# A change to a kernel

A Trainium2 kernel in raw Bass. Each change is traced through the code before it is run; then its result is given, and at the end why.

## The inputs

The reference program's inputs, by name, type and shape:

~~~text
x: float32 [16, 128, 256]
ctx_2048: float32 [16, 128, 256]
g_xattn: float32 [2]
g_ffn: float32 [2]
L0_xattn_time_decay: float32 [256]
L0_xattn_time_first: float32 [256]
L0_ffn_W_q: float32 [256, 128]
L0_ffn_keys: float32 [2, 64, 64]
L0_ffn_down_embed: float32 [512, 256]
L0_ffn_up_embed: float32 [512, 256]
L0_ffn_gate_w: float32 [256, 1024]
L0_ffn_up_w: float32 [256, 1024]
L0_ffn_down_w: float32 [1024, 256]
L1_xattn_Wq: float32 [256, 256]
L1_xattn_Wg: float32 [256, 256]
L1_xattn_bg: float32 [256]
L1_xattn_Wkv: float32 [512, 256]
L1_xattn_Wo: float32 [256, 256]
L1_ffn_expert_bias: float32 [8]
L1_ffn_gate_w: float32 [8, 256]
L1_ffn_w1: float32 [8, 128, 256]
L1_ffn_w2: float32 [8, 256, 128]
L1_ffn_w3: float32 [8, 128, 256]
L1_ffn_sw1: float32 [128, 256]
L1_ffn_sw2: float32 [256, 128]
L1_ffn_sw3: float32 [128, 256]
~~~

## The kernel

This version passes the check below. Parts that the changes do not touch are left out, as marked.

~~~python
from contextlib import ExitStack
import concourse.bass as bass
from concourse import mybir
ALU = mybir.AluOpType
ACT = mybir.ActivationFunctionType
F32 = mybir.dt.float32
F32R = mybir.dt.float32r
BF16 = mybir.dt.bfloat16
U32 = mybir.dt.uint32
AX_X = mybir.AxisListType.X
P = 128
NSEQ = 16
D = 256
C = D // P
GT = 4
GN = GT * P
NG = NSEQ // GT
NK = 64
TOPK = 8
NEXP = 512
EC = NEXP // P
HEADS = 16
HD = D // HEADS
HC = HEADS // C
KVW = P + HC
IC = 1024 // P
NE = 8
LN_EPS = 1e-5
Z_EPS = 1e-6
U_LEAST = -60.0
LOWEST = -3.0e38
BANKS = 6
FIRST_MAINS = 3
GROUPS = [range(FIRST_MAINS), range(FIRST_MAINS, NG)]
TILES = NG * GT
MOST_TILES = FIRST_MAINS * GT
def most_blocks(tiles):
    return (2 * P * tiles + NE * (P - 1)) // P
GROUP_BLOCKS = [most_blocks(len(mains) * GT) for mains in GROUPS]
GROUP_PAIRS = [(n + 1) // 2 for n in GROUP_BLOCKS]
PAIRS = sum(GROUP_PAIRS)
SENDS = 8
LATER = KVW + TOPK * TOPK + (3 + C) * NE + TOPK + C * P + 4 * NK + NE * TILES + MOST_TILES + max(GROUP_BLOCKS) + P
BG_ROW = 32
PAD = P + 1
MAIN_FIRST = [0, 8, 4, 12]
MLP_UNITS = IC + EC
LAG = 3
RING = LAG + 1
UP = 2 * D
PEER_UP = D
UPS = IC * UP + EC * PEER_UP
def block_cols(w):
    return PEER_UP if w >= IC else UP
def block_at(w):
    return min(w, IC) * UP + max(w - IC, 0) * PEER_UP
def pair_of(n):
    return (0, n) if n < GROUP_PAIRS[0] else (1, n - GROUP_PAIRS[0])
def pair_blocks(n):
    grp, i = pair_of(n)
    return min(2, GROUP_BLOCKS[grp] - 2 * i)
def steps(text):
    out = []
    for item in text.split(","):
        kind, g, *which = item.split()
        out += [(kind, int(g), int(part)) for part in which]
    return out
START = """wkv_in 0 0 1, wkv_in 1 0, setup 0 0, wkv_in 1 1, split 0 0, wkv_in 0 2, wkv_out 0 0, wkv_in 1 2,
# ... lines 69 to 73 left out
PLAN = {
# ... lines 75 to 132 left out
LAST = """mlp_out 3 0, attn_in 3 0, send 0 2 3 4, shared 0 0 1, attn_in 3 1, send 0 5 6, attn_in 3 2,
    attn 3 0 1 2 3, send 0 7 8, attn 3 4 5 6 7, send 0 9 10 11, load 0 0 1, shared 1 0 1, attn 3 8, shared 2 0 1, attn 3 9 10,
    moe_in 3 0, blk 0 0, moe_in 3 1, blk 0 1 2, moe_in 3 2, blk 0 3, moe 3 0 1, blk 0 4, place 1 0 1,
    send 1 12 13 14 15, blk 0 5 6 7 8 9 10 11 12 13 14 15 16 17 18, fetch 0 0 1, blk 0 19 20, gather 0 0, fetch 0 2,
    blk 0 21 22, gather 0 1, fetch 0 3, blk 0 23 24, gather 0 2, fetch 0 4, blk 0 25 26, gather 0 3, fetch 0 5,
    shared 3 0 1, gather 0 4, fetch 1 6, gather 0 5, fetch 1 7, gather 1 6 7"""
SCHED = steps(START)
for f in range(NG):
    for part in range(1, MLP_UNITS + 2):
# ... lines 142 to 146 left out
        if part in PLAN[("mlp", f)]:
            SCHED += steps(PLAN[("mlp", f)][part])
SCHED += steps(LAST)
APPLY = {"wkv_in": 1, "route_in": 1, "attn_in": 1, "moe_in": 1, "mlp_in": 0}
TRANSPOSE = {kind: part + 1 for kind, part in APPLY.items()}
XN_ORDER = {s[:2]: n for n, s in enumerate(s for s in SCHED if APPLY.get(s[0]) == s[2])}
SPLIT_ORDER = {s: n for n, s in enumerate(s for s in XN_ORDER if s[0] == "mlp_in")}
STATS_ORDER = {s[:2]: n for n, s in enumerate(s for s in SCHED if s[0] in APPLY and s[0] != "mlp_in" and s[2] == 0)}
ALL_UNITS = [("mlp", f, u) for f in range(NG) for u in range(MLP_UNITS)]
ROUTE_TURN = {s[1]: n for n, s in enumerate(s for s in SCHED if s[0] == "route" and s[2] == 2)}
HID_TURN = {s: n + 1 for n, s in enumerate(s for s in ALL_UNITS if s[2] >= IC)}
def prep_seqs(g):
    return [2 * g, 2 * g + 1, 2 * g + 8, 2 * g + 9]
def main_seqs(f):
    return [MAIN_FIRST[f] + t for t in range(GT)]
def build(nc, io):
    with ExitStack() as ctx:
        def sb(name, shape, dt=F32):
            return ctx.enter_context(nc.sbuf_tensor(name, shape, dt))
        def sem(name):
            return ctx.enter_context(nc.semaphore(name))
        ring = [ctx.enter_context(nc.psum_tensor(f"ring{k}", [P, GN], F32)) for k in range(BANKS)]
        acc = [ctx.enter_context(nc.psum_tensor(f"acc{k}", [P, 2, D], F32)) for k in range(2)]
        x_nat = sb("x_nat", [P, NSEQ, D])
# ... lines 171 to 177 left out
        later = sb("later", [P, LATER])
        at = [0]
        def const(width):
            at[0] += width
            return later[:, at[0] - width:at[0]]
# ... lines 183 to 190 left out
        full_at = const(MOST_TILES)
        block_no = const(max(GROUP_BLOCKS))
        earlier = const(P)
        wq0 = const(C * P).rearrange("p (c m) -> p c m", c=C)
        keys_bd = const(4 * NK).rearrange("p (a m) -> p a m", a=2)
        key_iota = sb("key_iota", [P, NK, TOPK], BF16)
        rank_w = sb("rank_w", [P, TOPK], BF16)
# ... lines 198 to 218 left out
        rstd = sb("rstd", [P, 2, GT])
        v_t = [sb(f"v_t{c}", [P, GN]) for c in range(C)]
        main_a = [sb(f"main_a{c}", [P, 2, GT * PAD]) for c in range(C)]
        main_b = [sb(f"main_b{c}", [P, 2, GN]) for c in range(C)]
        logits_of = [sb(f"logits{k}", [P, 2 * GT, NK]) for k in range(2)]
        top_v = sb("top_v", [P, 8, TOPK])
        top_i = sb("top_i", [P, 8, TOPK], U32)
# ... lines 226 to 236 left out
        k_r = [sb(f"k_r{k}", [P, D]) for k in range(2)]
# ... lines 238 to 244 left out
        q_f = sb("q_f", [P, C, GN])
        gate_s = sb("gate_s", [P, 2, 2 * D])
# ... lines 247 to 264 left out
        row_bias = sb("row_bias", [P, TILES, 2])
        slots = sb("slots", [P, TILES, 2], U32)
        block_e = sb("block_e", [P, 2, max(GROUP_BLOCKS)], U32)
        counts = sb("counts", [P, 3, NE])
        ones = sb("ones", [P, P])
        row_data = sb("row_data", [BG_ROW + 1, GN], F32R)
        bg_h = row_data[BG_ROW:, 0:D].unsqueeze(1)
        bg_l = row_data[BG_ROW:, D:].unsqueeze(1)
        row_sel = sb("row_sel", [BG_ROW + 1, NE], F32R)
        one = row_sel[BG_ROW:, 0:1]
        stage = [sb(f"stage{k}", [P, UP]) for k in range(2)]
        up_l = sb("up_l", [P, UPS], F32R)
        with nc.sbuf_tensor("up_h", [P, UPS], F32R) as up_h:
            pass
        up_e = sb("up_e", [P, UPS])
        w_down = sb("w_down", [P, MLP_UNITS, D])
        x_rows, y_rows = ([nc.dram_tensor(f"{name}_rows{grp}", (n * P, D), F32, kind="Internal").ap()
                           for grp, n in enumerate(GROUP_BLOCKS)] for name in "xy")
        w_shared = stage[0][:, :].rearrange("p (a m) -> p a m", m=P)
        w_shared_down = stage[1][:, 0:D]
        zeros = k_r[0][:, :]
        hid_shared = [kv_sum[:, MAIN_FIRST[g]:MAIN_FIRST[g] + 2, :].rearrange("p b m -> p (b m)")[:, 0:GN]
                      for g in range(NG)]
        free_words = kv_sum[:, MAIN_FIRST[0] + 2:MAIN_FIRST[0] + GT, :].rearrange("p b m -> p (b m)")
        to_send = [main_a[k % 2][:, :, :].rearrange("p s n -> p (s n)")[:, k // 2 * D:(k // 2 + 1) * D]
                   for k in range(SENDS)]
        x_blocks = [main_b[k % 2][:, k // 2, :].rearrange("p (j d) -> p j d", j=2) for k in range(4)]
        x_block_t = [act_s[k][:, :].rearrange("p (c n) -> p c n", c=C) for k in range(2)]
        y_blocks = [act_s[2 + k] for k in range(2)]
        hid_blocks = [rows[:, :, :].rearrange("p r n -> p (r n)") for rows in (pairs, pair_rep)]
        hid_block_t = [pair_d[:, :, :].rearrange("p r n -> p (r n)"), k_r[1][:, :]]
        y_fetched = [q_f, gate_s]
        bank_full = [sem(f"bank_full{k}") for k in range(BANKS)]
        bank_free = [sem(f"bank_free{k}") for k in range(BANKS)]
        small_loaded = sem("small_loaded")
# ... lines 300 to 335 left out
        rows_cleared = sem("rows_cleared")
        row_sent = [sem(f"row_sent{k}") for k in range(SENDS)]
        blocks_loaded = [sem(f"blocks_loaded{k}") for k in range(4)]
        block_tanh = sem("block_tanh")
        y_stored = [sem(f"y_stored{k}") for k in range(2)]
        y_back = [sem(f"y_back{k}") for k in range(2)]
        y_added = sem("y_added")
        zeros_ready = sem("zeros_ready")
# ... lines 344 to 353 left out
        def block_source(w):
            return io["w_mlp"][w] if w < IC else io["w_peer"][w - IC]
        place = {}
        last_xt_read = {}
        def full(eng, key):
            k, n = place[key]
            eng.wait_ge(bank_full[k], n)
            return ring[k]
        def freed(eng, key):
            k, n = place[key]
            eng.wait_ge(bank_free[k], n)
        def weigh_values(eng, g, c):
            ee_a, ee_b, v = ee_a_of[g], ee_b_of[g], v_of[g]
            eng.wait_ge(ctx_loaded[g], 16 * C)
            freed(eng, (("wkv_in", g), "T", c))
            eng.tensor_tensor(ee_b[c][:, 0, :], ee_b[c][:, 1, :], v[c][:, :], ALU.mult)
            va = ee_a[c][:, :, :].rearrange("p s (t j) -> p s t j", t=GT)[:, :, :, 1:]
            return eng.tensor_tensor(va[:, 0], va[:, 1], v[c][:, :].rearrange("p (t j) -> p t j", t=GT), ALU.mult)
        def free_sem(key):
            return bank_free[place[key][0]]
        def unit_of(f, u):
            return f * MLP_UNITS + u
        def hidden_made(eng, n):
            kind, f, u = ALL_UNITS[n]
            if ALL_UNITS[n] in HID_TURN:
                eng.wait_ge(hid_ready, HID_TURN[ALL_UNITS[n]])
            else:
                freed(eng, ((kind, f), "B", u))
        def sent(eng, grp):
            for k in range(SENDS):
                done = sum(1 for g in range(GROUPS[grp][-1] + 1) for n in range(2 * GT) if (g * 2 * GT + n) % SENDS == k)
                eng.wait_ge(row_sent[k], 16 * done)
        def stored(eng, grp):
            done = sum(GROUP_PAIRS[:grp + 1])
            for k in range(2):
                eng.wait_ge(y_stored[k], 16 * ((done - k + 1) // 2))
        def xt_wait(eng, n):
            if n > 0:
                k, turn = place[last_xt_read[n - 1]]
                eng.wait_ge(bank_full[k], turn)
        key_iota_f = act_s[3][:, :]
        bg_f = act_s[0][BG_ROW:BG_ROW + 1, 0:D].unsqueeze(1)
# ... lines 396 to 399 left out
        def _(pe):
            uses = [0]
            def open_bank(key):
                k, n = uses[0] % BANKS, uses[0] // BANKS + 1
                uses[0] += 1
                place[key] = (k, n)
                if n > 1:
                    pe.wait_ge(bank_free[k], n - 1)
                return ring[k]
            def close_bank(key, last):
                last.then_inc(bank_full[place[key][0]], 1)
            def transpose_xn(step):
                n = XN_ORDER[step]
                pe.wait_ge(xn_ready, n + 1)
                for c in range(C):
                    key = (step, "T", c)
                    bank = open_bank(key)
                    for t in range(GT):
                        last = pe.transpose(bank[:, t * P:(t + 1) * P], xn[n % 2][:, t, c * P:(c + 1) * P], ident)
                    close_bank(key, last)
            def three_pass(out, wh, wl, xh, xl, first, final):
                pe.matmul(out, wl, xh, start=first, stop=False, skip_group_check=True)
                pe.matmul(out, wh, xl, start=False, stop=False, skip_group_check=True)
                return pe.matmul(out, wh, xh, start=False, stop=final, skip_group_check=True)
            def block_up(step, name, u, place_of):
                key = (step, name, u)
                bank = open_bank(key)
                first = block_at(u)
                for c in range(C):
                    cols = slice(first + place_of(c) * P, first + (place_of(c) + 1) * P)
                    last = three_pass(bank[:, :], up_h[:, cols], up_l[:, cols], xt_h[:, c, :], xt_l[:, c, :],
                                      c == 0, c == C - 1)
                close_bank(key, last)
                return key
            def down(f, u):
                n = unit_of(f, u)
                if u == 0 and f > 0:
                    pe.wait_ge(acc_free, 2 * f)
                hidden_made(pe, n)
                final = u == MLP_UNITS - 1
                for t in range(GT):
                    tok = slice(t * P, (t + 1) * P)
                    last = pe.matmul(acc[t // 2][:, t % 2, :], act_s[n % RING][:, tok], w_down[:, u, :],
                                     start=u == 0 and t % 2 == 0, stop=final, skip_group_check=True)
                last.then_inc(down_done, 1)
            def shared_down(g):
                pe.wait_ge(acc_free, 2 * (NG + g))
                pe.wait_ge(shared_ready, g + 1)
                for t in range(GT):
                    last = pe.matmul(acc[t // 2][:, t % 2, :], hid_shared[g][:, t * P:(t + 1) * P], w_shared_down,
                                     start=t % 2 == 0, stop=True, skip_group_check=True)
                last.then_inc(down_done, 1)
            def transpose_blocks(n):
                pe.wait_ge(blocks_loaded[n % 4], 16 * (n // 4 + 1))
                key = (("blk", n), "T")
                bank = open_bank(key)
                for c in range(C):
                    for j in range(pair_blocks(n)):
                        last = pe.transpose(bank[:, (c * 2 + j) * P:(c * 2 + j + 1) * P],
                                            x_blocks[n % 4][:, j, c * P:(c + 1) * P], ident)
                close_bank(key, last)
            def block_expert(n, j):
                grp, i = pair_of(n)
                return pe.value_load(block_e[0:1, grp, 2 * i + j:2 * i + j + 1], min_val=0, max_val=NE - 1)
            def block_ups(n, experts):
                freed(pe, (("blk", n), "T"))
                key = (("blk", n), "U")
                bank = open_bank(key)
                for j, e in enumerate(experts):
                    for c in range(C):
                        last = pe.matmul(bank[:, j * 2 * P:(j + 1) * 2 * P], x_block_t[n % 2][:, c, j * P:(j + 1) * P],
                                         up_e[:, bass.ds(e * UP + c * 2 * P, 2 * P)], start=c == 0, stop=c == C - 1)
                close_bank(key, last)
            def transpose_hidden(n):
                freed(pe, (("blk", n), "U"))
                key = (("blk", n), "H")
                bank = open_bank(key)
                for j in range(pair_blocks(n)):
                    last = pe.transpose(bank[:, j * P:(j + 1) * P], hid_blocks[n % 2][:, j * P:(j + 1) * P], ident)
                close_bank(key, last)
            def block_downs(n, experts):
                freed(pe, (("blk", n), "H"))
                key = (("blk", n), "D")
                bank = open_bank(key)
                for j, e in enumerate(experts):
                    last = pe.matmul(bank[:, j * D:(j + 1) * D], hid_block_t[n % 2][:, j * P:(j + 1) * P],
                                     w_down[:, bass.ds(e, 1), :].rearrange("p u d -> p (u d)"), start=True, stop=True)
                close_bank(key, last)
            def spread(step, name, k):
                key = (step, name)
                bank = open_bank(key)
                pe.matmul(bank[:, :], sel_exps[:, k, :], exps_t_l[:, :], start=True, stop=False)
                last = pe.matmul(bank[:, :], sel_exps[:, k, :], exps_t_h[:, :], start=False, stop=True)
                close_bank(key, last)
# ... lines 494 to 496 left out
            def once(name, sem, n):
                if name not in first_use:
                    first_use.add(name)
                    pe.wait_ge(sem, n)
# ... lines 501 to 710 left out
        def _(act):
            def split_high(w):
                first, cols = block_at(w), block_cols(w)
                act.wait_ge(stage_loaded[w % 2], 32 * (w // 2 + 1))
                act.activation(up_h[:, first:first + cols], stage[w % 2][:, 0:cols], ACT.Copy).then_inc(wsplit_h, 1)
            def cast_consts():
                act.wait_ge(later_loaded, 16)
                act.wait_ge(sel_loaded, 64)
                act.activation(key_iota[:, :, :].rearrange("p a b -> p (a b)"), key_iota_f, ACT.Copy)
                act.activation(rank_w[:, :], rank_f, ACT.Copy)
                act.activation(row_sel[:, :], row_sel_f[0:BG_ROW + 1, :], ACT.Copy)
                act.activation(bg_h, bg_f, ACT.Copy)
                act.activation(identb[:, :], ident, ACT.Copy)
                act.activation(sel_picks[:, :, :].rearrange("k c p -> k (c p)"), sel_picks_f, ACT.Copy)
                act.activation(sel_exps[:, :, :].rearrange("k c p -> k (c p)"), sel_exps_f,
                               ACT.Copy).then_inc(casts_ready, 1)
# ... lines 727 to 731 left out
            for kind, g, part in SCHED:
                step = (kind, g)
                ee_a, ee_b = ee_a_of[g], ee_b_of[g]
                if kind == "wkv_in" and part == 2:
# ... lines 736 to 739 left out
                    for c in range(C):
                        bank = full(act, (step, "T", c))
                        act.activation(ee_b[c][:, 1, :], bank[:, :], ACT.Exp, bias=bias_b[:, c:c + 1])
                        act.activation(ee_a[c][:, 1, :].rearrange("p (t s) -> p t s", t=GT)[:, :, 1:],
                                       bank[:, :].rearrange("p (t s) -> p t s", t=GT), ACT.Exp,
                                       bias=bias_a[:, c:c + 1]).then_inc(free_sem((step, "T", c)), 1)
                elif kind == "kv" and part < GT:
                    t = part
# ... lines 748 to 754 left out
                    act.activation(v_x[n % 2][:, :, 0:P], bank[:, D:].rearrange("p (c m) -> p c m", c=C),
                                   ACT.Copy).then_inc(free_sem((step, "K", t)), 1)
                elif kind == "split":
                    split_high(part)
                elif kind == "casts" and part == 0:
                    cast_consts()
                elif kind == "route_in" and part == 2:
                    for c in range(C):
                        bank = full(act, (step, "T", c))
                        act.activation(ee_b[c][:, 1, :], bank[:, :], ACT.Copy).then_inc(free_sem((step, "T", c)), 1)
                elif kind == "route" and part == 0:
                    bank = full(act, (step, "Q"))
                    if g > 1:
                        act.wait_ge(routes_ready, ROUTE_TURN[0 if g == 2 else 2] + 1)
                    act.activation(logits_of[g == 1][:, :, :].rearrange("p a b -> p (a b)"), bank[:, :], ACT.Copy).then_inc(free_sem((step, "Q")), 1)
                elif kind == "route" and part == 1:
                    bank = full(act, (step, "R"))
                    act.activation(logits_of[g == 1][:, :, :].rearrange("p a b -> p (a b)"), bank[:, :],
                                   ACT.Copy).then_inc(free_sem((step, "R")), 1)
                elif kind == "route" and part == 4:
                    act.wait_ge(diff_ready, ROUTE_TURN[g] + 1)
                    act.activation(pair_d[:, :, :], pair_d[:, :, :], ACT.Exp)
                    act.activation(exps[:, g, :, 0:TOPK + NK], exps[:, g, :, 0:TOPK + NK], ACT.Exp).then_inc(exp_ready, 1)
                elif kind == "mlp_in" and part == 2:
                    xt_wait(act, SPLIT_ORDER[step])
                    for c in range(C):
                        bank = full(act, (step, "T", c))
                        act.activation(xt_h[:, c, :], bank[:, :], ACT.Copy).then_inc(high_ready, 1)
                elif kind in ("attn_in", "moe_in") and part == 2:
                    for c in range(C):
                        bank = full(act, (step, "T", c))
                        act.activation(xt_f[:, c, :], bank[:, :], ACT.Copy).then_inc(free_sem((step, "T", c)), 1)
                elif kind == "attn" and part < 2:
                    c = part
# ... lines 789 to 798 left out
                elif kind == "attn" and part == 8:
                    for c in range(C):
                        bank = full(act, (step, "T", c))
                        act.activation(er_s[:, c, :], bank[:, :], ACT.Copy).then_inc(free_sem((step, "T", c)), 1)
                elif kind == "moe" and part == 0:
                    bank = full(act, (step, "S"))
                    act.activation(s_e[:, :, :], bank[:, 0:GT * NE].rearrange("p (t e) -> p t e", t=GT), ACT.Exp,
                                   scale=-1.0).then_inc(free_sem((step, "S")), 1)
                elif kind == "peer_in":
                    bank = full(act, (("peer_in", g), "PT"))
                    act.activation(picks_t[:, :], bank[0:TOPK + NK, 0:GN // 2].bitcast(BF16),
                                   ACT.Copy).then_inc(free_sem((("peer_in", g), "PT")), 1)
                    bank = full(act, (("peer_in", g), "ET"))
                    act.activation(exps_t_h[:, :], bank[0:TOPK + NK + 1, :], ACT.Copy).then_inc(exps_high, 1)
                elif kind == "mlp":
                    u = part - 1
                    if u < MLP_UNITS:
# ... lines 816 to 822 left out
                        if u == IC:
                            hidden_made(act, n - 1)
                            bank = full(act, (step, "EY"))
                            act.activation(host_s[:, 0, :], bank[:, :], ACT.Copy).then_inc(free_sem((step, "EY")), 1)
                elif kind == "moe":
                    bank = full(act, (step, "A"))
                    act.activation(hid_shared[g], bank[:, :], ACT.Tanh, scale=0.5).then_inc(shared_tanh, 1)
                elif kind == "send":
# ... lines 831 to 834 left out
                    for k in range(2):
                        n = 2 * t + k
                        if n >= SENDS:
                            act.wait_ge(row_sent[n % SENDS], 16 * (n // SENDS))
                        act.activation(to_send[n % SENDS], x_nat[:, b, :], ACT.Identity, bias=row_bias[:, t, k:k + 1],
                                       scale=row_scale[:, t, k:k + 1]).then_inc(rows_scaled, 1)
                elif kind == "blk":
                    n = part
                    if n < PAIRS:
# ... lines 844 to 848 left out
                        act.activation(x_block_t[n % 2][:, :, 0:wide],
                                       bank[:, :].rearrange("p (c n) -> p c n", c=C)[:, :, 0:wide],
                                       ACT.Copy).then_inc(free_sem(key), 1)
                    if 1 <= n <= PAIRS:
                        bank = full(act, (("blk", n - 1), "U"))
# ... lines 854 to 859 left out
                    if 2 <= n <= PAIRS + 1:
# ... lines 861 to 864 left out
                        wide = pair_blocks(n - 2) * P
                        act.activation(hid_block_t[n % 2][:, 0:wide], bank[:, 0:wide], ACT.Copy).then_inc(free_sem(key), 1)
                    if n >= 3:
                        key = (("blk", n - 3), "D")
                        bank = full(act, key)
                        if n >= 5:
                            act.wait_ge(y_stored[(n - 3) % 2], 16 * ((n - 3) // 2))
                        wide = pair_blocks(n - 3) * D
                        act.activation(y_blocks[(n - 3) % 2][:, 0:wide], bank[:, 0:wide], ACT.Copy,
                                       scale=gates[:, 3:4]).then_inc(free_sem(key), 1)
        @block.vector
        def _(dve):
            links = [0]
            def link(ins):
                links[0] += 1
                ins.then_inc(dve_link, 1)
                dve.wait_ge(dve_link, links[0])
            def free(key, ins):
                ins.then_inc(free_sem(key), 1)
                freed(dve, key)
# ... lines 885 to 919 left out
            def residual(out, bank, gate):
                return dve.scalar_tensor_tensor(out, bank, gates[:, gate:gate + 1], out, ALU.mult, ALU.add)
            for kind, g, part in SCHED:
# ... lines 923 to 1202 left out
                                      ALU.min).then_inc(slots_ready, 1)
                    dve.wait_ge(slots_ready, g + 1)
                elif kind == "blk":
                    n = part - 1
                    if 0 <= n < PAIRS:
                        wide = pair_blocks(n)
                        bank = full(dve, (("blk", n), "U"))
# ... lines 1210 to 1212 left out
                        link(dve.scalar_tensor_tensor(a, a, 1.0, both[:, :, 0, :], ALU.add, ALU.mult))
                        dve.tensor_tensor(a, both[:, :, 1, :], a, ALU.mult).then_inc(free_sem((("blk", n), "U")), 1)
                elif kind == "gather":
                    q = part
                    b = main_seqs(q // 2)[2 * (q % 2)]
                    out = x_nat[:, b:b + 2, :].rearrange("p t d -> p (t d)")
                    dve.wait_ge(y_back[q % 2], 64 * (q // 2 + 1))
                    link(dve.tensor_tensor(out, out, y_fetched[q % 2][:, 0, :], ALU.add))
                    dve.tensor_tensor(out, out, y_fetched[q % 2][:, 1, :], ALU.add).then_inc(y_added, 1)
        @block.gpsimd
        def _(pool):
            def split_low(w):
                first, cols = block_at(w), block_cols(w)
                low = up_l[:, first:first + cols]
                pool.wait_ge(wsplit_h, w + 1)
                pool.tensor_tensor(low, stage[w % 2][:, 0:cols], up_h[:, first:first + cols].bitcast(F32),
                                   ALU.subtract).then_inc(wsplit_l, 1)
# ... lines 1230 to 1237 left out
            last.then_inc(pool_setup, 1)
            pool.wait_ge(pool_setup, 1)
            for kind, g, part in SCHED:
                step = (kind, g)
                ee_a, ee_b, v = ee_a_of[g], ee_b_of[g], v_of[g]
                if step in STATS_ORDER and part == 0:
                    n = STATS_ORDER[step]
                    pool.wait_ge(var_ready, n + 1)
                    pool.tensor_tensor(rstd[:, n % 2, :], var_eps[:, n % 2, :], minus_half[:, :],
                                       ALU.pow).then_inc(rstd_ready, 1)
                elif kind == "wkv_in" and part == 2:
                    for c in range(g == 0, C):
                        weigh_values(pool, g, c).then_inc(ev_ready, 1)
                elif kind == "wkv_out" and part == 1:
                    for c in range(C):
                        past = ee_a[c][:, 0, :].rearrange("p (t j) -> p t j", t=GT)[:, :, 0:P]
                        own = ee_b[c][:, 0, :].rearrange("p (t j) -> p t j", t=GT)
                        pool.wait_ge(scanned, C * g + c + 1)
                        pool.tensor_tensor(own, past, own, ALU.add).then_inc(past_added, 1)
                elif kind == "wkv_out" and part in (3, 5):
                    c = part // 2 - 1
                    pool.wait_ge(past_added, C * g + c + 1)
                    pool.wait_ge(recip_ready, C * g + c + 1)
                    pool.tensor_tensor(ee_b[c][:, 0, :], ee_b[c][:, 0, :], ee_b[c][:, 1, :],
                                       ALU.mult).then_inc(y_ready, 1)
                elif kind == "split":
                    split_low(part)
                elif kind == "clear":
                    pool.wait_ge(k_ready, NSEQ)
                    pool.memset(zeros, 0.0).then_inc(zeros_ready, 1)
                elif kind == "send":
                    t = part
                    pool.wait_ge(slots_ready, g + 1)
                    pool.wait_ge(rows_cleared, 32)
                    for k in range(2):
                        n = 2 * t + k
                        pool.wait_ge(rows_scaled, n + 1)
                        pool.indirect_dma_start(x_rows[g], bass.IndirectOffsetOnAxis(ap=slots[:, t, k:k + 1], axis=0),
                                                to_send[n % SENDS], None).then_inc(row_sent[n % SENDS], 16)
                elif kind == "fetch":
                    q = part
                    stored(pool, g)
                    if q >= 2:
                        pool.wait_ge(y_added, q - 1)
                    for h in range(2):
                        for k in range(2):
                            pool.indirect_dma_start(
                                y_fetched[q % 2][:, k, h * D:(h + 1) * D], None, y_rows[g],
                                bass.IndirectOffsetOnAxis(ap=slots[:, 2 * q + h, k:k + 1], axis=0)).then_inc(y_back[q % 2], 16)
        @block.sync
        def _(sp):
            def load_x(g):
                for p in range(2):
                    b = prep_seqs(g)[2 * p]
                    sp.dma_start(x_nat[:, b:b + 2, :],
                                 io["x"][b:b + 2].rearrange("b p d -> p b d")).then_inc(x_loaded[g], 16)
            def load_block(w):
                if w >= MLP_UNITS:
                    return
                if w >= 2:
                    sp.wait_ge(wsplit_l, w - 1)
                cols = block_cols(w)
                sp.dma_start(stage[w % 2][:, 0:cols], block_source(w)[:, 0:cols]).then_inc(stage_loaded[w % 2], 16)
                sp.dma_start(w_down[:, w, :], block_source(w)[:, cols:]).then_inc(stage_loaded[w % 2], 16)
            def load_ctx(g):
                for c in range(C):
                    sp.dma_start(v_of[g][c][:, :], io["ctx_t"][g, :, c, :]).then_inc(ctx_loaded[g], 16)
            def load_pair(n):
                if n >= PAIRS:
                    return
                grp, i = pair_of(n)
                sent(sp, grp)
                if n >= 4:
                    full(sp, (("blk", n - 4), "T"))
                wide = pair_blocks(n)
                sp.dma_start(x_blocks[n % 4][:, 0:wide, :],
                             x_rows[grp][i * 2 * P:(i * 2 + wide) * P].rearrange("(j p) d -> p j d", p=P)).then_inc(
                    blocks_loaded[n % 4], 16)
            load_x(0)
# ... lines 1317 to 1328 left out
            for kind, g, part in SCHED:
# ... lines 1330 to 1346 left out
                elif kind == "clear":
                    sp.wait_ge(zeros_ready, 1)
                    for grp, n in enumerate(GROUP_BLOCKS):
                        sp.dma_start(x_rows[grp].rearrange("(p n) d -> p n d", p=P),
                                     zeros.unsqueeze(1).broadcast_to([P, n, D])).then_inc(rows_cleared, 16)
                    sp.wait_ge(wsplit_l, MLP_UNITS)
                    sp.dma_start(stage[0][:, :], io["w_moe"][0][:, 0:UP]).then_inc(shared_loaded, 16)
                    sp.dma_start(w_shared_down, io["w_moe"][0][:, UP:]).then_inc(shared_loaded, 16)
# ... lines 1355 to 1360 left out
                    load_pair(part)
                elif kind == "blk":
                    load_pair(part + 2)
                    if part >= 3:
                        n = part - 3
                        grp, i = pair_of(n)
                        freed(sp, (("blk", n), "D"))
                        wide = pair_blocks(n)
                        sp.dma_start(y_rows[grp][i * 2 * P:(i * 2 + wide) * P].rearrange("(j p) d -> p j d", p=P),
                                     y_blocks[n % 2][:, 0:wide * D].rearrange("p (j d) -> p j d", j=wide)).then_inc(
                            y_stored[n % 2], 16)
                elif kind == "gather":
                    sp.wait_ge(y_added, part + 1)
                    b = main_seqs(part // 2)[2 * (part % 2)]
                    sp.dma_start(io["out"][b:b + 2].rearrange("b p d -> p b d"),
                                 x_nat[:, b:b + 2, :]).then_inc(out_stored, 16)
                    stores += 1
            sp.wait_ge(out_stored, 16 * stores)
def kernel(**inputs):
# ... lines 1380 to 1383 left out
    def chunked(w):
        return np.ascontiguousarray(w.reshape(-1, P, w.shape[-1]).transpose(1, 0, 2))
    def blocks(ups, down):
        up = np.stack(ups).reshape(len(ups), C, P, -1, P).transpose(3, 2, 1, 0, 4)
        return np.concatenate([up.reshape(-1, P, C * len(ups) * P), down.reshape(-1, P, D)], 2)
    def everywhere(v):
        return np.ascontiguousarray(np.broadcast_to(v, (P,) + v.shape))
# ... lines 1391 to 1412 left out
    arrays = {
# ... lines 1414 to 1418 left out
        "later": np.concatenate([
            mask.astype(f32), everywhere(np.repeat(np.arange(TOPK, dtype=f32), TOPK)),
            everywhere(np.arange(NE, dtype=f32)), everywhere(a["L1_ffn_expert_bias"]),
            everywhere(TOPK - np.arange(TOPK, dtype=f32)), score_rows, chunked(a["L1_ffn_gate_w"].T).reshape(P, -1),
            *(everywhere(np.tile(np.minimum(np.arange(GT * len(mains), dtype=f32), 1), NE)) for mains in GROUPS),
            everywhere(P * np.arange(MOST_TILES, dtype=f32)), everywhere(np.arange(max(GROUP_BLOCKS), dtype=f32)),
            np.triu(np.ones((P, P), f32), 1),
            chunked(a["L0_ffn_W_q"]).reshape(P, -1),
            keys_bd.reshape(P, -1)], 1),
        "key_iota": everywhere(np.repeat(np.arange(NK, dtype=f32), TOPK)),
# ... lines 1429 to 1440 left out
    for name, v in arrays.items():
        v = np.ascontiguousarray(v)
        feeds[f"in_{name}"] = v
        io[name] = nc.dram_tensor(f"in_{name}", v.shape, mybir.dt.from_np(v.dtype), kind="ExternalInput").ap()
    io["out"] = nc.dram_tensor("out_x", (NSEQ, P, D), F32, kind="ExternalOutput").ap()
# ... lines 1446 to 1449 left out
~~~

## The check

Each version is built for the chip and then run in the instruction-level simulator with its race detector on. The run must end, and the outputs must be finite and agree with the reference within bounds. A version can fail by a data race, a semaphore race, a deadlock, NaN or inf, wrong values, a read of memory that it has not written, or a refusal by the build. The simulator fills memory that was never written with NaN and refuses most reads of bytes that still belong to an earlier tile. The race detector takes semaphore waits and drains, with what follows from them, as order. Queue order serves between TensorE's matmuls and transposes, except in the row-tile case below; on another engine it does not order a compute instruction's write after an earlier compute instruction's read, whatever the distance. It also counts as data races, when nothing orders them, two engines on one PSUM bank and 32-partition quadrant, reads included; two matmuls from different row tiles of one tiling mode into one bank and quadrant; and two Pool instructions in which different Q7 cores both read or both write the same 16 partitions, the cores being counted from each operand's start partition. A wait on an engine's compute instruction covers its earlier compute instructions. Most reads of SBUF or PSUM bytes last written under another tensor's name are refused, padding included.

## Change 1, to the kernel above

~~~diff
--- before.py
+++ after.py
@@ -40,7 +40,9 @@
 GROUP_PAIRS = [(n + 1) // 2 for n in GROUP_BLOCKS]
 PAIRS = sum(GROUP_PAIRS)
 SENDS = 8
-LATER = KVW + TOPK * TOPK + (3 + C) * NE + TOPK + C * P + 4 * NK + NE * TILES + MOST_TILES + max(GROUP_BLOCKS) + P
+ROW = D + 1
+OUT_ROWS = 2 * P * TILES
+LATER = KVW + TOPK * TOPK + (3 + C) * NE + TOPK + C * P + 4 * NK + NE * TILES + MOST_TILES + max(GROUP_BLOCKS) + P + 2 * TILES
 BG_ROW = 32
 PAD = P + 1
 MAIN_FIRST = [0, 8, 4, 12]
@@ -133,9 +135,10 @@
 LAST = """mlp_out 3 0, attn_in 3 0, send 0 2 3 4, shared 0 0 1, attn_in 3 1, send 0 5 6, attn_in 3 2,
     attn 3 0 1 2 3, send 0 7 8, attn 3 4 5 6 7, send 0 9 10 11, load 0 0 1, shared 1 0 1, attn 3 8, shared 2 0 1, attn 3 9 10,
     moe_in 3 0, blk 0 0, moe_in 3 1, blk 0 1 2, moe_in 3 2, blk 0 3, moe 3 0 1, blk 0 4, place 1 0 1,
-    send 1 12 13 14 15, blk 0 5 6 7 8 9 10 11 12 13 14 15 16 17 18, fetch 0 0 1, blk 0 19 20, gather 0 0, fetch 0 2,
-    blk 0 21 22, gather 0 1, fetch 0 3, blk 0 23 24, gather 0 2, fetch 0 4, blk 0 25 26, gather 0 3, fetch 0 5,
-    shared 3 0 1, gather 0 4, fetch 1 6, gather 0 5, fetch 1 7, gather 1 6 7"""
+    blk 0 5 6, send 1 12, blk 0 7, send 1 13, blk 0 8, send 1 14, blk 0 9, send 1 15, blk 0 10 11 12 13 14 15 16 17 18, fetch 0 0 1,
+    blk 0 19, gather 0 0, fetch 0 2, blk 0 20, gather 0 1, fetch 0 3, blk 0 21, gather 0 2, fetch 0 4, blk 0 22,
+    gather 0 3, fetch 0 5, blk 0 23, gather 0 4, blk 0 24, gather 0 5, blk 0 25 26, shared 3 0 1, fetch 1 6 7,
+    gather 1 6 7"""
 SCHED = steps(START)
 for f in range(NG):
     for part in range(1, MLP_UNITS + 2):
@@ -191,6 +194,7 @@
         full_at = const(MOST_TILES)
         block_no = const(max(GROUP_BLOCKS))
         earlier = const(P)
+        home = const(2 * TILES).rearrange("p (t k) -> p t k", k=2)
         wq0 = const(C * P).rearrange("p (c m) -> p c m", c=C)
         keys_bd = const(4 * NK).rearrange("p (a m) -> p a m", a=2)
         key_iota = sb("key_iota", [P, NK, TOPK], BF16)
@@ -219,7 +223,8 @@
         rstd = sb("rstd", [P, 2, GT])
         v_t = [sb(f"v_t{c}", [P, GN]) for c in range(C)]
         main_a = [sb(f"main_a{c}", [P, 2, GT * PAD]) for c in range(C)]
-        main_b = [sb(f"main_b{c}", [P, 2, GN]) for c in range(C)]
+        main_b_words = sb("main_b", [P, C * 2 * GN + 8])
+        main_b = [main_b_words[:, c * 2 * GN:(c + 1) * 2 * GN].rearrange("p (s n) -> p s n", s=2) for c in range(C)]
         logits_of = [sb(f"logits{k}", [P, 2 * GT, NK]) for k in range(2)]
         top_v = sb("top_v", [P, 8, TOPK])
         top_i = sb("top_i", [P, 8, TOPK], U32)
@@ -278,22 +283,24 @@
             pass
         up_e = sb("up_e", [P, UPS])
         w_down = sb("w_down", [P, MLP_UNITS, D])
-        x_rows, y_rows = ([nc.dram_tensor(f"{name}_rows{grp}", (n * P, D), F32, kind="Internal").ap()
-                           for grp, n in enumerate(GROUP_BLOCKS)] for name in "xy")
+        x_rows = [nc.dram_tensor(f"x_rows{grp}", (n * P, ROW), F32, kind="Internal").ap()
+                  for grp, n in enumerate(GROUP_BLOCKS)]
+        y_rows = nc.dram_tensor("y_rows", (OUT_ROWS + P, D), F32, kind="Internal").ap()
         w_shared = stage[0][:, :].rearrange("p (a m) -> p a m", m=P)
         w_shared_down = stage[1][:, 0:D]
-        zeros = k_r[0][:, :]
+        spare_row = v_t[0][:, 0:ROW]
         hid_shared = [kv_sum[:, MAIN_FIRST[g]:MAIN_FIRST[g] + 2, :].rearrange("p b m -> p (b m)")[:, 0:GN]
                       for g in range(NG)]
         free_words = kv_sum[:, MAIN_FIRST[0] + 2:MAIN_FIRST[0] + GT, :].rearrange("p b m -> p (b m)")
-        to_send = [main_a[k % 2][:, :, :].rearrange("p s n -> p (s n)")[:, k // 2 * D:(k // 2 + 1) * D]
+        to_send = [main_a[k % 2][:, :, :].rearrange("p s n -> p (s n)")[:, k // 2 * ROW:(k // 2 + 1) * ROW]
                    for k in range(SENDS)]
-        x_blocks = [main_b[k % 2][:, k // 2, :].rearrange("p (j d) -> p j d", j=2) for k in range(4)]
+        x_blocks = [main_b_words[:, k * 2 * ROW:(k + 1) * 2 * ROW].rearrange("p (j d) -> p j d", j=2) for k in range(4)]
         x_block_t = [act_s[k][:, :].rearrange("p (c n) -> p c n", c=C) for k in range(2)]
         y_blocks = [act_s[2 + k] for k in range(2)]
         hid_blocks = [rows[:, :, :].rearrange("p r n -> p (r n)") for rows in (pairs, pair_rep)]
         hid_block_t = [pair_d[:, :, :].rearrange("p r n -> p (r n)"), k_r[1][:, :]]
-        y_fetched = [q_f, gate_s]
+        y_fetched = [words[:, :, :].rearrange("p h n -> p (h n)").rearrange("p (t k d) -> p t k d", t=2, k=2)
+                     for words in (q_f, gate_s)]
         bank_full = [sem(f"bank_full{k}") for k in range(BANKS)]
         bank_free = [sem(f"bank_free{k}") for k in range(BANKS)]
         small_loaded = sem("small_loaded")
@@ -337,7 +344,7 @@
         row_sent = [sem(f"row_sent{k}") for k in range(SENDS)]
         blocks_loaded = [sem(f"blocks_loaded{k}") for k in range(4)]
         block_tanh = sem("block_tanh")
-        y_stored = [sem(f"y_stored{k}") for k in range(2)]
+        y_sent = [sem(f"y_sent{k}") for k in range(2)]
         y_back = [sem(f"y_back{k}") for k in range(2)]
         y_added = sem("y_added")
         zeros_ready = sem("zeros_ready")
@@ -383,10 +390,11 @@
             for k in range(SENDS):
                 done = sum(1 for g in range(GROUPS[grp][-1] + 1) for n in range(2 * GT) if (g * 2 * GT + n) % SENDS == k)
                 eng.wait_ge(row_sent[k], 16 * done)
-        def stored(eng, grp):
-            done = sum(GROUP_PAIRS[:grp + 1])
+        def y_done(eng, n):
             for k in range(2):
-                eng.wait_ge(y_stored[k], 16 * ((done - k + 1) // 2))
+                blocks = sum(pair_blocks(m) for m in range(k, n, 2))
+                if blocks:
+                    eng.wait_ge(y_sent[k], 16 * blocks)
         def xt_wait(eng, n):
             if n > 0:
                 k, turn = place[last_xt_read[n - 1]]
@@ -836,7 +844,8 @@
                         n = 2 * t + k
                         if n >= SENDS:
                             act.wait_ge(row_sent[n % SENDS], 16 * (n // SENDS))
-                        act.activation(to_send[n % SENDS], x_nat[:, b, :], ACT.Identity, bias=row_bias[:, t, k:k + 1],
+                        act.activation(to_send[n % SENDS][:, D:].bitcast(U32), home[:, t, k:k + 1], ACT.Copy)
+                        act.activation(to_send[n % SENDS][:, 0:D], x_nat[:, b, :], ACT.Identity, bias=row_bias[:, t, k:k + 1],
                                        scale=row_scale[:, t, k:k + 1]).then_inc(rows_scaled, 1)
                 elif kind == "blk":
                     n = part
@@ -868,7 +877,8 @@
                         key = (("blk", n - 3), "D")
                         bank = full(act, key)
                         if n >= 5:
-                            act.wait_ge(y_stored[(n - 3) % 2], 16 * ((n - 3) // 2))
+                            blocks = sum(pair_blocks(m) for m in range((n - 3) % 2, n - 3, 2))
+                            act.wait_ge(y_sent[(n - 3) % 2], 16 * blocks)
                         wide = pair_blocks(n - 3) * D
                         act.activation(y_blocks[(n - 3) % 2][:, 0:wide], bank[:, 0:wide], ACT.Copy,
                                        scale=gates[:, 3:4]).then_inc(free_sem(key), 1)
@@ -1215,10 +1225,10 @@
                 elif kind == "gather":
                     q = part
                     b = main_seqs(q // 2)[2 * (q % 2)]
-                    out = x_nat[:, b:b + 2, :].rearrange("p t d -> p (t d)")
-                    dve.wait_ge(y_back[q % 2], 64 * (q // 2 + 1))
-                    link(dve.tensor_tensor(out, out, y_fetched[q % 2][:, 0, :], ALU.add))
-                    dve.tensor_tensor(out, out, y_fetched[q % 2][:, 1, :], ALU.add).then_inc(y_added, 1)
+                    out = x_nat[:, b:b + 2, :]
+                    dve.wait_ge(y_back[q % 2], 16 * (q // 2 + 1))
+                    link(dve.tensor_tensor(out, out, y_fetched[q % 2][:, :, 0, :], ALU.add))
+                    dve.tensor_tensor(out, out, y_fetched[q % 2][:, :, 1, :], ALU.add).then_inc(y_added, 1)
         @block.gpsimd
         def _(pool):
             def split_low(w):
@@ -1264,7 +1274,9 @@
                     split_low(part)
                 elif kind == "clear":
                     pool.wait_ge(k_ready, NSEQ)
-                    pool.memset(zeros, 0.0).then_inc(zeros_ready, 1)
+                    pool.memset(spare_row[:, 0:D], 0.0)
+                    pool.iota(spare_row[:, D:].bitcast(U32), [[0, 1]], base=OUT_ROWS,
+                              channel_multiplier=1).then_inc(zeros_ready, 1)
                 elif kind == "send":
                     t = part
                     pool.wait_ge(slots_ready, g + 1)
@@ -1274,16 +1286,14 @@
                         pool.wait_ge(rows_scaled, n + 1)
                         pool.indirect_dma_start(x_rows[g], bass.IndirectOffsetOnAxis(ap=slots[:, t, k:k + 1], axis=0),
                                                 to_send[n % SENDS], None).then_inc(row_sent[n % SENDS], 16)
-                elif kind == "fetch":
-                    q = part
-                    stored(pool, g)
-                    if q >= 2:
-                        pool.wait_ge(y_added, q - 1)
-                    for h in range(2):
-                        for k in range(2):
-                            pool.indirect_dma_start(
-                                y_fetched[q % 2][:, k, h * D:(h + 1) * D], None, y_rows[g],
-                                bass.IndirectOffsetOnAxis(ap=slots[:, 2 * q + h, k:k + 1], axis=0)).then_inc(y_back[q % 2], 16)
+                elif kind == "blk" and part >= 3:
+                    n = part - 3
+                    grp, i = pair_of(n)
+                    freed(pool, (("blk", n), "D"))
+                    for j in range(pair_blocks(n)):
+                        pool.indirect_dma_start(
+                            y_rows, bass.IndirectOffsetOnAxis(ap=x_blocks[n % 4][:, j, D:].bitcast(U32), axis=0),
+                            y_blocks[n % 2][:, j * D:(j + 1) * D], None).then_inc(y_sent[n % 2], 16)
         @block.sync
         def _(sp):
             def load_x(g):
@@ -1309,6 +1319,7 @@
                 sent(sp, grp)
                 if n >= 4:
                     full(sp, (("blk", n - 4), "T"))
+                    y_done(sp, n - 3)
                 wide = pair_blocks(n)
                 sp.dma_start(x_blocks[n % 4][:, 0:wide, :],
                              x_rows[grp][i * 2 * P:(i * 2 + wide) * P].rearrange("(j p) d -> p j d", p=P)).then_inc(
@@ -1347,8 +1358,8 @@
                 elif kind == "clear":
                     sp.wait_ge(zeros_ready, 1)
                     for grp, n in enumerate(GROUP_BLOCKS):
-                        sp.dma_start(x_rows[grp].rearrange("(p n) d -> p n d", p=P),
-                                     zeros.unsqueeze(1).broadcast_to([P, n, D])).then_inc(rows_cleared, 16)
+                        sp.dma_start(x_rows[grp].rearrange("(n p) d -> p n d", p=P),
+                                     spare_row.unsqueeze(1).broadcast_to([P, n, ROW])).then_inc(rows_cleared, 16)
                     sp.wait_ge(wsplit_l, MLP_UNITS)
                     sp.dma_start(stage[0][:, :], io["w_moe"][0][:, 0:UP]).then_inc(shared_loaded, 16)
                     sp.dma_start(w_shared_down, io["w_moe"][0][:, UP:]).then_inc(shared_loaded, 16)
@@ -1361,14 +1372,14 @@
                     load_pair(part)
                 elif kind == "blk":
                     load_pair(part + 2)
-                    if part >= 3:
-                        n = part - 3
-                        grp, i = pair_of(n)
-                        freed(sp, (("blk", n), "D"))
-                        wide = pair_blocks(n)
-                        sp.dma_start(y_rows[grp][i * 2 * P:(i * 2 + wide) * P].rearrange("(j p) d -> p j d", p=P),
-                                     y_blocks[n % 2][:, 0:wide * D].rearrange("p (j d) -> p j d", j=wide)).then_inc(
-                            y_stored[n % 2], 16)
+                elif kind == "fetch":
+                    q = part
+                    y_done(sp, sum(GROUP_PAIRS[:g + 1]))
+                    if q >= 2:
+                        sp.wait_ge(y_added, q - 1)
+                    rows = slice(q * 4 * P, (q + 1) * 4 * P)
+                    sp.dma_start(y_fetched[q % 2].rearrange("p t k d -> p (t k) d"),
+                                 y_rows[rows].rearrange("(a p) d -> p a d", p=P)).then_inc(y_back[q % 2], 16)
                 elif kind == "gather":
                     sp.wait_ge(y_added, part + 1)
                     b = main_seqs(part // 2)[2 * (part % 2)]
@@ -1422,7 +1433,7 @@
             everywhere(TOPK - np.arange(TOPK, dtype=f32)), score_rows, chunked(a["L1_ffn_gate_w"].T).reshape(P, -1),
             *(everywhere(np.tile(np.minimum(np.arange(GT * len(mains), dtype=f32), 1), NE)) for mains in GROUPS),
             everywhere(P * np.arange(MOST_TILES, dtype=f32)), everywhere(np.arange(max(GROUP_BLOCKS), dtype=f32)),
-            np.triu(np.ones((P, P), f32), 1),
+            np.triu(np.ones((P, P), f32), 1), np.arange(P, dtype=f32)[:, None] + P * np.arange(2 * TILES, dtype=f32),
             chunked(a["L0_ffn_W_q"]).reshape(P, -1),
             keys_bd.reshape(P, -1)], 1),
         "key_iota": everywhere(np.repeat(np.arange(NK, dtype=f32), TOPK)),
~~~

### Trace

1. Hunks in order.
- Constants: ROW = 257, OUT_ROWS = 4096, LATER + 32.
- LAST: group 1 sends spread among blk steps; fetches, gathers and shared 3 moved.
- `home`: a [P, 16, 2] view of `later`.
- `main_b_words`: one tensor of 2056 words under both `main_b` views.
- DRAM: `x_rows` becomes 257 wide; one `y_rows` of 4224 rows replaces two tensors.
- `spare_row` in v_t[0] replaces `zeros` in k_r[0]; `to_send`, `x_blocks` and `y_fetched` get new views.
- Semaphores: `y_sent` for `y_stored`, and `y_done` for `stored`.
- ACT: one extra activation per send, and a new wait before y_blocks.
- DVE gather: new shapes, and y_back counts 16 per fetch.
- Pool: memset and iota on `spare_row`; fetch gathers removed; scatters of y_blocks added at blk.
- SP: y_done in load_pair, clear layout changed, y stores removed, plain fetch DMA added.
- Host: home values added.

2. Sizes. GROUP_BLOCKS = 4088//128 = 31 and 2040//128 = 15. GROUP_PAIRS = 16 and 8, so PAIRS = 24. Pairs 15 and 23 hold one block each. Four x_blocks take 4·2·257 = 2056 words, exactly main_b_words. Slot 3 of to_send in each main_a ends at 1028 of 1032. Growth is 128 + 32 bytes, and the total cannot be formed here.

3. Constants. `home` is cut after `earlier` and before `wq0`, and the host array sits between triu and W_q. Its value is p + 128·(2t+k), at most 4095, exact in fp32. ACT writes it through `bitcast(U32)`, so integers are stored. ACT's wait on later_loaded is in cast_consts. Both operands are SBUF, legal for ACT.

4. The send pair. The index activation has no increment; the following one increments rows_scaled, and a wait on it covers the earlier. Reuse at n = 8 waits row_sent ≥ 16 before both. Lines 831 to 834, which guard the first use, are left out.

5. spare_row. Does anything still read v_t[0] when Pool writes it? Pool's weighing instructions increment ev_ready, feeding the scans; `pool.wait_ge(k_ready, NSEQ)` covers the kv work's reads, and Pool's earlier waits on past_added cover its own weighing reads. The v_of mapping and any later use of v_t are left out. Memset covers columns 0 to 255 and iota column 256, from the same start partition, so each Q7 core keeps its partitions. zeros_ready sits on the later instruction. All 257 words are written before SP reads them.

6. Clearing. With "(n p) d -> p n d", row n·128 + p of x_rows receives partition p's spare row, holding index 4096 + p. A block's 128 padding indices are therefore distinct and at most 4223, inside 4224. Sends wait rows_cleared ≥ 32 and overwrite real slots with real homes.

7. x_blocks lifetime. For load_pair(4), y_done(sp, 1) sums pair_blocks(0) = 2 and waits y_sent[0] ≥ 32. For n = 5, y_done(sp, 2) waits ≥ 32 on both. For n = 23, y_done(sp, 20) covers pair 19. Each overwrite thus follows the scatter using that index column. The scatter follows `freed(pool, (("blk", n), "D"))`, which descends from PE's wait on blocks_loaded.

8. Can that wait deadlock? At blk p, SP loads p+2 and needs y of p-2, made at step p+1. PE at step p+1 needs load p+1, issued at SP step p-1. At p = 6, send 12 lies between and needs nothing later from SP. At p = 19, SP waits for step 20; DVE first runs gather 0, whose fetch 0 precedes blk 19. At p = 20, gather 1 needs fetch 1, also issued. At p = 21, gather 2 needs fetch 2, issued before blk 20. From p = 22 load_pair returns at once. Fetch 0 after blk 18 waits for pairs 0 to 15, and pair 15 is scattered at blk 18. No cycle appears.

9. Semaphore counts. ACT for pair 2 waits y_sent[0] ≥ 32 before refilling y_blocks[0], so pair 2 cannot add to a wait for pair 0. For row_sent, the fourth use waits for 48 before its send, so SP's wait for 48 cannot be met by that use. y_back gets 16 per fetch, and fetch 2 waits y_added ≥ 1. These counts agree.

10. Gather values. Row q·512 + a·128 + p with a = 2t'+k equals home for tile 2q+t'. Output and y_fetched slices are both [P, 2, 256]. Shared 3 stands before gathers 6 and 7. Values agree with the old sum.

11. Fetch against scatters. Fetch 0 reads rows 0 to 511 of y_rows while pairs 16 and up may be scattering. The group 1 indices are 3072 to 4095 or the spare ones, so actual bytes are disjoint, though the tensor is now shared.

12. Scatter against scatter. Real homes are unique; are the spare ones? Partition p's padding in every block of both groups carries 4096 + p. The loop over j issues two indirect DMAs back to back, with the only wait before the loop. Group 0 has 3072 real rows in 3968, leaving 896 padding rows over 128 spare rows. For even loads of 384 per expert, 24 blocks are filled and blocks 24 to 30 are pure padding; pair 12 is blocks 24 and 25, both writing rows 4096 to 4223. Uneven loads put padding at block tails, still with many repeats: 896 rows over 128 indices.

13. Does anything order those writes? ACT waits on y_sent only for pair n-2, so j = 0 and j = 1 of one pair have no order, and pair n against n+1 has none either. The Trainium skill's DMA page states that two DMAs on one queue or engine are not ordered and only the completion semaphore orders them. Nothing reads the spare rows, and zero inputs give zero outputs, so numbers stay right. The overlap in DRAM remains. The old sends also overlapped in time into x_rows, but their slots name distinct rows; the old y stores went to distinct ranges.

14. Weighing. Shapes, counts, schedule and values close. The outstanding fault is the unordered write of the same spare rows of y_rows by neighbouring scatters, arising from padding that always exists. It would escape only if the indices of indirect DMAs were not followed by the check. The forecast is a data race in DRAM.

Verdict before the run: it fails with a data race (chance of passing: 42 in 100).

### Result

The version failed with a data race.

~~~text
RaceCondition: Single-core race (core 0)
WRITE(y_rows) without proper synchronization with prior op WRITE(y_rows) that updates y_sent0 to 208, but this WRITE only waited on y_sent0 >= 192. Both are SDMA packets (numbered per (queue, engine) ring, over the whole run, in the order their producers registered them): prior is packet #56 on SWDGE queue 0 (qPoolDynamic) engine 7; current is packet #57 on SWDGE queue 0 (qPoolDynamic) engine 7: same ring (engine 7), but no packet from #56 up to (not including) #57 carries DMB or WB, and a bit on the later packet itself orders nothing before it. Remedy: DMB or WB on the earlier packet (or one  [cut]
Prior Instruction I-6676 :  PL DMACopy out=[dt.float32@y_rows_set:[[256, 4224], [1, 256]]] in=[dt.float32@act_s2_set:[[512, 128], [1, 256]], dt.uint32@main_b_set+256:[[2056, 128], [1, 1]], R[Pool_last_index_6674]] queue=qPoolDynamic mode=Copy oob_is_err=True cce_op=AluOpType.bypass single_packet=False ant_dge_precooked=False  update:S[y_sent0]+=16
Current Instruction I-6679 :  PL DMACopy out=[dt.float32@y_rows_set:[[256, 4224], [1, 256]]] in=[dt.float32@act_s2_set+256:[[512, 128], [1, 256]], dt.uint32@main_b_set+513:[[2056, 128], [1, 1]], R[Pool_last_index_6677]] queue=qPoolDynamic mode=Copy oob_is_err=True cce_op=AluOpType.bypass single_packet=False ant_dge_precooked=False  update:S[y_sent0]+=16
~~~

## Trying a fix

Steps 12 and 13 found this fault. The six even pairs before pair 12 give y_sent0 192; 208 is pair 12's j = 0, and I-6679 is its j = 1. The repair must order each scatter after its predecessor, within and between pairs. Pool issues them all, so its waits suffice. The message is cut.

~~~diff
--- before.py
+++ after.py
@@ -1291,5 +1291,9 @@
                     grp, i = pair_of(n)
                     freed(pool, (("blk", n), "D"))
+                    y_done(pool, n)
+                    before = sum(pair_blocks(m) for m in range(n % 2, n, 2))
                     for j in range(pair_blocks(n)):
+                        if j > 0:
+                            pool.wait_ge(y_sent[n % 2], 16 * (before + j))
                         pool.indirect_dma_start(
                             y_rows, bass.IndirectOffsetOnAxis(ap=x_blocks[n % 4][:, j, D:].bitcast(U32), axis=0),
~~~

Every scatter now waits for the full count of all earlier ones, so repeated spare rows are written in order. Each wait counts only DMAs that Pool has already issued, so it cannot deadlock, and later increments follow the counted ones. No space is added. The remaining risk is a fault after pair 12 that the race hid, such as a fetch from the shared y_rows or a reused buffer; a pass is likely. Chance of passing: 85 in 100.

The patched version passed the check.

The run confirms that the waits end the race and that no later fault showed; it was not run on a chip. It cures the fault, since padding can repeat spare rows in any two scatters, and gives up all overlap between scatters. "The repair must order each scatter after its predecessor" is too strong: a distinct spare row for each padding slot would also remove the overlap, untried here. The two added waits were not tested apart.

## Why change 1 failed

The deciding rule comes from the message and the Trainium skill's DMA page: a shared ring does not order two DMA writes; a kernel author orders them by a completion wait. Before the change, each pair was stored to its own range of rows, so the stores needed no order among themselves. A chip would likely be unharmed (not run): fetches read only rows 0 to 4095, so no one reads the contested bytes.

The trace in hindsight. The forecast was right. Steps 12 and 13 decided it, and both hold. Step 12 even named pair 12, though from assumed loads of 384 per expert; the actual loads are not printed.

The failing run settles the doubt in step 14: the check does report such indirect scatters. That run stopped early and left step 8's deadlock argument open; the patched version ran to its end with the same schedule and further waits on Pool, and met no deadlock. Steps 4 and 5 leaned on left-out lines, and said so. The zero outputs in step 13 rest partly on left-out hidden-layer lines.

To carry over. When plain stores to separate ranges become indexed scatters, check the indices carried by padding rows as well as real ones: a shared dump row makes neighbouring DMAs write the same bytes, and a common queue does not order them.
